# A change to a kernel

A Trainium2 kernel in raw Bass. Each change is traced through the code before it is run; then its result is given, and at the end why.

## The inputs

From the reference program:

~~~python
kernel_name = 'mk_cond_resid_d1_seqx_r4_ac04f9'
~~~

The reference program's inputs, by name, type and shape:

~~~text
x: float32 [32, 64, 1024]
cond_512: float32 [32, 128]
L0_cond_weights: float32 [4, 64, 64, 3]
L0_cond_biases: float32 [4, 64]
L0_cond_mod_w: float32 [4, 64, 128]
L0_cond_mod_b: float32 [4, 64]
~~~

## The kernel

This version passes the check below. Parts that the changes do not touch are left out, as marked.

~~~python
from contextlib import ExitStack
import concourse.bass as bass
from concourse import mybir
F32 = mybir.dt.float32
F32R = mybir.dt.float32r
ACT = mybir.ActivationFunctionType
ALU = mybir.AluOpType
AX_X = mybir.AxisListType.X
P = 128
PASSES = ((0, 0), (0, 1), (1, 0))
BLUR = (1, 3, 3, 1)
BLURS = (1, 6, 15, 20, 15, 6, 1)
EYES = (0, 3, 6, 15, 20)
V_S0, V_A0, V_B0, V_E1, V_E2, V_D3, V_C, V_SB1, V_SB2, NVEC = range(10)
def modulated_conv_kernel(nc, x, cond, weights, biases, mod_w, mod_b, out):
    B, C, L = x.shape
    LAYERS, _, _, K = weights.shape
    STYLE = cond.shape[1]
    PAIRS = B // 2
    HALF = L // 2
    SCALE2 = 1.0 / (C * K * K)
    SCALE = float(SCALE2 ** 0.5)
    EPS = 1e-8
    BP = B + 2
    XW = L + 12
    NXS = HALF + 6
    NJ = (HALF + 4) // 2
    NM = HALF - 2
    NR, NA, NF, NH = 3, 2, 5, 7
    EDGE = 3
    ctx = ExitStack()
    with ctx:
        def sb(name, shape, dt=F32):
            return ctx.enter_context(nc.sbuf_tensor(name, shape, dt))
        def ps(name, shape):
            return ctx.enter_context(nc.psum_tensor(name, shape, F32))
        def sem(name):
            return ctx.enter_context(nc.semaphore(name))
        def per_slot(make, name, *a):
            return [make(f"{name}{s}", *a) for s in range(2)]
        ident = sb("ident", [P, P])
        wn = sb("wn", [C, LAYERS, C, K])
        mwn = sb("mwn", [P, 2, STYLE])
        cn = sb("cn", [B, STYLE])
        bn = sb("bn", [LAYERS, 2, C])
        biases2 = sb("biases2", [P, 2, LAYERS])
        mbias, bias = biases2[:, 0], biases2[:, 1]
        mwT = sb("mwT", [P, LAYERS, 2, C])
        cT = sb("cT", [P, B])
        style = sb("style", [P, LAYERS, B])
        style2 = sb("style2", [P, LAYERS, B])
        wsq = sb("wsq", [C, LAYERS, C, K])
        wsum = sb("wsum", [C, LAYERS, C])
        wsumT = sb("wsumT", [C, LAYERS, 2, C])
# ... lines 55 to 59 left out
        vec = sb("vec", [P, NVEC, BP])
        eyes = sb("eyes", [C, len(EYES), C])
        F_st = sb("F_st", [P, NF, C])
        V_st = sb("V_st", [P, 2, P])
        V_hl = sb("V_hl", [P, 2, 2, P], F32R)
        G_mv = sb("G_mv", [P, NA, C])
        w0T = sb("w0T", [P, K, C])
        w0_st = sb("w0_st", [P, 2, P])
# ... lines 68 to 71 left out
        z_st = sb("z_st", [P, 3, P])
        o_st = sb("o_st", [P, 3, C])
        xe = sb("xe", [C, 2, B, 8])
        xse = sb("xse", [C, 2, B, 8])
        x0e = sb("x0e", [C, 2, B, 7])
        ye = sb("ye", [P, 2, B, 6])
        ze = sb("ze", [P, 2, B, 5])
# ... lines 79 to 81 left out
        xin = [per_slot(sb, f"xin{par}_", [P, XW]) for par in range(2)]
# ... lines 83 to 91 left out
        p_l0 = per_slot(ps, "p_l0", [P, 2, 512])
        p_out = per_slot(ps, "p_out", [P, 512])
        p_R = ps("p_R", [P, 512])
        p_H = ps("p_H", [P, 512])
        zeroed = sem("zeroed")
        ident_made = sem("ident_made")
        eyes_made = sem("eyes_made")
        w_loaded = sem("w_loaded")
        mw_loaded = sem("mw_loaded")
        cond_loaded = sem("cond_loaded")
        b_loaded = sem("b_loaded")
        e_loaded = sem("e_loaded")
        x_loaded = [per_slot(sem, f"x_loaded{par}_") for par in range(2)]
        put = {n: sem(f"put_{n}") for n in ("styleT", "w02T", "wsumT", "style", "demod", "FT", "oT",
                                            "x0e", "ye", "ze", "oe", "zc", "oc")}
        copied = {n: sem(f"copied_{n}") for n in ("styleT", "w0_st", "w0h", "G_mv", "F_st", "Vh", "w02T", "o_st")}
        made = {n: sem(f"made_{n}") for n in ("wsum", "wsumT", "style2", "dt", "s0", "vec", "V", "w0l", "y_st",
                                              "zc", "xse", "x0e", "ye", "ze", "yc", "c", "oe")}
        pool_step = sem("pool_step")
        dve_step = sem("dve_step")
        act_step = sem("act_step")
# ... lines 113 to 132 left out
        def wait(eng, s, value):
            if not isinstance(value, int) or value > 0:
                eng.wait_ge(s, value)
        def col(v, n, lo=0, hi=P):
            return vec[lo:hi, v, bass.ds(n, 1)]
        block = ctx.enter_context(nc.Block())
        @block.gpsimd
        def _(pool):
            pool.dma_start(cn[:], cond).then_inc(cond_loaded, 16)
            pool.dma_start(bn[:, 0, :], mod_b).then_inc(b_loaded, 16)
            pool.dma_start(bn[:, 1, :], biases).then_inc(b_loaded, 16)
            for par in range(2):
                for s in range(2):
                    pool.memset(xin[par][s][:, 0:2], 0.0).then_inc(zeroed, 1)
                    pool.memset(xin[par][s][:, L:XW], 0.0).then_inc(zeroed, 1)
            pool.memset(ident[:], 0.0).then_inc(zeroed, 1)
            pool.memset(eyes[:], 0.0).then_inc(zeroed, 1)
            pool.wait_ge(zeroed, 10)
            pool.affine_select(out=ident[:], in_=ident[:], compare_op=ALU.not_equal, fill=1.0, base=0,
                               pattern=[[-1, P]], channel_multiplier=1).then_inc(ident_made, 1)
            for e, v in enumerate(EYES[1:], 1):
                pool.affine_select(out=eyes[:, e], in_=eyes[:, e], compare_op=ALU.not_equal, fill=float(v), base=0,
                                   pattern=[[-1, C]], channel_multiplier=1).then_inc(eyes_made, 1)
            for t in (w0_st, vec, V_st, z_st, xe, x0e, ye, ze):
                pool.memset(t[:], 0.0).then_inc(zeroed, 1)
            pool.wait_ge(w_loaded, 16)
            pool.wait_ge(zeroed, 18)
            V = [wn[:, 2, :, K - 1 - b] for b in range(K)]
            for rows, places in ((0, ((0, 0, 0), (1, 0, 2), (1, C, 1))), (C, ((0, 0, 1), (0, C, 0), (1, C, 2)))):
                if rows:
                    pool.wait_ge(pool_step, 3)
                for st, cols, k in places:
                    pool.tensor_copy(V_st[rows:rows + C, st, cols:cols + C], V[k]).then_inc(pool_step, 1)
            pool.wait_ge(pool_step, 6)
            count = 18
            for s in range(2):
                for rows, block in ((slice(0, C), NH), (slice(C, P), 0)):
                    pool.wait_ge(zeroed, count)
                    pool.memset(H_st[s][rows, :, block, :].bitcast(F32), 0.0).then_inc(zeroed, 1)
                    count += 1
            pool.wait_ge(zeroed, count)
            pool.wait_ge(made["s0"], 1)
            pool.wait_ge(e_loaded, 32)
            for side in range(2):
                pool.tensor_tensor(xse[:, side], xe[:, side],
                                   vec[0:C, V_S0, 0:B].unsqueeze(2).to_broadcast([C, B, 8]), ALU.mult)\
                    .then_inc(made["xse"], 1)
            pool.wait_ge(made["oe"], 1)
            def put_edges(p):
                for s in range(2):
                    wait(pool, stored[s], 16 * p)
                    n = p * 2 + s
                    pool.tensor_copy(ot[s][:, 0:EDGE], oe[:, bass.ds(n, 1), 0, :].rearrange("c a n -> c (a n)"))\
                        .then_inc(edge_put[s], 1)
                    pool.tensor_copy(ot[s][:, L - EDGE:L], oe[:, bass.ds(n, 1), 1, :].rearrange("c a n -> c (a n)"))\
                        .then_inc(edge_put[s], 1)
            put_edges(0)
            with pool.Fori(1, PAIRS) as p:
                put_edges(p)
        @block.sync
        def _(sp):
            sp.dma_start(mwn[:], mod_w.rearrange("(t l) c s -> (l c) t s", t=2)).then_inc(mw_loaded, 16)
            sp.dma_start(wn[:], weights.rearrange("l o i k -> o l i k")).then_inc(w_loaded, 16)
            def load(s, p, par):
                n = p * 2 + s
                wait(sp, xl_made[s], p - 1)
                wait(sp, xr_made[s], p - 1)
                src = x[bass.ds(n, 1), :, :].rearrange("a c l -> (a c) l")
                sp.dma_start(xin[par][s][0:C, 2:2 + L], src).then_inc(x_loaded[par][s], 16)
                sp.dma_start(xin[par][s][C:P, 1:1 + L], src).then_inc(x_loaded[par][s], 16)
            def place_H(p):
                wait(sp, Hl_made, p + 1)
                wait(sp, main_done[1], p)
                sp.dma_start(H_st[1][0:C, :, 0:NH, :].bitcast(F32), H_hl[C:P].bitcast(F32)).then_inc(H_placed[1], 16)
                sp.dma_start(H_st[1][C:P, :, 1:NH + 1, :].bitcast(F32), H_hl[C:P].bitcast(F32)).then_inc(H_placed[1], 16)
            def store(s, p):
                n = p * 2 + s
                wait(sp, out_made[s], 2 * (p + 1))
                wait(sp, edge_put[s], 2 * (p + 1))
                dst = out[bass.ds(n, 1), :, :].rearrange("a c l -> (a c) l")
                sp.dma_start(dst, ot[s][:]).then_inc(stored[s], 16)
            sp.wait_ge(zeroed, 8)
            load(0, 0, 0)
            load(1, 0, 0)
            load(0, 1, 1)
            load(1, 1, 1)
            sp.wait_ge(zeroed, 15)
            sp.dma_start(xe[:, 0, :, 1:8], x[:, :, 0:7].rearrange("b c n -> c b n")).then_inc(e_loaded, 16)
            sp.dma_start(xe[:, 1, :, 0:7], x[:, :, L - 7:L].rearrange("b c n -> c b n")).then_inc(e_loaded, 16)
            place_H(0)
            def turn(p, par):
                load(0, p + 2, par)
                store(0, p)
                load(1, p + 2, par)
                place_H(p + 1)
                store(1, p)
            load(0, 2, 0)
            load(1, 2, 0)
            place_H(1)
            store(0, 0)
            store(1, 0)
            turn(1, 1)
            with sp.Fori(1, PAIRS // 2 - 1) as i:
                turn(i * 2, 0)
                turn(i * 2 + 1, 1)
            p = PAIRS - 2
            store(0, p)
            place_H(p + 1)
            store(1, p)
            for s in range(2):
                store(s, PAIRS - 1)
            for s in range(2):
                sp.wait_ge(stored[s], 16 * PAIRS)
        @block.tensor
        def _(pe):
            pe.wait_ge(ident_made, 1)
            pe.wait_ge(mw_loaded, 16)
            pe.wait_ge(cond_loaded, 16)
            for t in range(2):
                pe.transpose(p_l0[0][:, 0, t * P:(t + 1) * P], mwn[:, t, :], ident[:])
            pe.transpose(p_l0[0][:, 0, 2 * P:2 * P + B], cn[:], ident[0:B, 0:B]).then_inc(put["styleT"], 1)
            pe.wait_ge(b_loaded, 32)
            for j in range(2):
                b0 = LAYERS * B + j * LAYERS
                for h in range(2):
                    pe.matmul(p_l0[0][h * C:(h + 1) * C, 1, b0:b0 + LAYERS], bn[:, j, :], ident[0:LAYERS, 0:LAYERS],
                              start=True, stop=True)
            pe.wait_ge(copied["styleT"], 1)
            for l in range(LAYERS):
                ins = pe.matmul(p_l0[0][:, 1, l * B:(l + 1) * B], mwT[:, l].rearrange("p a c -> p (a c)"), cT[:],
                                start=True, stop=True)
            ins.then_inc(put["style"], 1)
            pe.wait_ge(w_loaded, 16)
            for l in (0, 2):
                for k in range(K):
                    c0 = (l // 2 * K + k) * C
                    for h in range(2):
                        ins = pe.matmul(p_out[0][h * C:(h + 1) * C, c0:c0 + C], wn[:, l, :, k], ident[0:C, 0:C],
                                        start=True, stop=True)
            pe.wait_ge(zeroed, 10)
            for h, block, k in ((0, 0, 2), (1, 0, None), (0, 1, 0), (1, 1, 1)):
                c0 = (2 * K + block) * C
                ins = pe.matmul(p_out[0][h * C:(h + 1) * C, c0:c0 + C], wn[:, 3, :, 0 if k is None else k],
                                eyes[:, 0] if k is None else ident[0:C, 0:C], start=True, stop=True)
            ins.then_inc(put["w02T"], 1)
            pe.wait_ge(made["wsum"], 1)
            for l in range(LAYERS):
                ins = pe.transpose(p_l0[1][0:C, 0, l * C:(l + 1) * C], wsum[:, l, :], ident[0:C, 0:C])
            ins.then_inc(put["wsumT"], 1)
            eye = {v: eyes[:, e] for e, v in enumerate(EYES)}
            eye[1] = ident[0:C, 0:C]
            def blurred(bank, layer, blur, stacks):
                for m in range(stacks):
                    for j in range(K):
                        for h in range(2):
                            c = 2 * m + h
                            terms = [(k, blur[c - k]) for k in range(K) if 0 <= c - k < len(blur)] or [(0, 0)]
                            if j < len(terms):
                                k, v = terms[j]
                                ins = pe.matmul(bank[h * C:(h + 1) * C, m * C:(m + 1) * C], wn[:, layer, :, k],
                                                eye[v], start=(j == 0), stop=(j == len(terms) - 1),
                                                skip_group_check=True)
                return ins
            pe.wait_ge(eyes_made, 4)
            blurred(p_out[1], 3, BLUR, 3).then_inc(put["oT"], 1)
            pe.wait_ge(made["wsumT"], 1)
            pe.wait_ge(made["style2"], 1)
            for l in range(LAYERS):
                ins = pe.matmul(p_l0[1][:, 1, l * B:(l + 1) * B], wsumT[:, l].rearrange("p a c -> p (a c)"),
                                style2[0:C, l, :], start=True, stop=True)
            ins.then_inc(put["demod"], 1)
            def compose_R(p):
                for s in range(2):
                    wait(pe, Al_made[s], p + 1)
                    wait(pe, R_evac[s], p)
                for q, (a, b) in enumerate(PASSES):
                    for st in range(2):
                        ins = pe.matmul(p_R[:, st * 2 * C:(st + NA) * 2 * C], V_hl[:, a, st, :],
                                        A_sb[:, b].rearrange("p a s c -> p (a s c)"),
                                        start=(q == 0 and st == 0), stop=(q == 2 and st == 1),
                                        skip_group_check=True)
                ins.then_inc(R_done, 1)
            def compose_H(p):
                wait(pe, Hl_made, p)
                wait(pe, R_evac[0], p + 1)
                wait(pe, R_evac[1], p + 1)
                for c in range(NF):
                    for s in range(2):
                        ins = pe.matmul(p_H[s * C:(s + 1) * C, c * C:(c + NR) * C], F_st[:, c, :],
                                        R_sb[s][:].rearrange("p a c -> p (a c)"), start=(c == 0), stop=(c == NF - 1),
                                        skip_group_check=True)
                ins.then_inc(H_done, 1)
            def layer0(s, p):
                wait(pe, xl_made[s], p + 1)
                wait(pe, x0_evac[s], p)
                for bank in range(2):
                    for q, (a, b) in enumerate(PASSES):
                        for st in range(2):
                            e0 = bank * NJ + st
                            ins = pe.matmul(p_l0[s][:, bank, 0:NJ], w0_hl[:, a, st, :], xs[s][:, b, e0:e0 + NJ],
                                            start=(q == 0 and st == 0), stop=(q == 2 and st == 1))
                ins.then_inc(l0_done[s], 1)
            def main(s, p):
                if s == 0:
                    wait(pe, H_placed[0], 2 * (p + 1))
                else:
                    wait(pe, H_placed[1], 32 * (p + 1))
                wait(pe, x0l_made[s], p + 1)
                wait(pe, out_made[s], 2 * p)
                for q, (a, b) in enumerate(PASSES):
                    for t in range(4):
                        blk = NH - 1 - 2 * t
                        ins = pe.matmul(p_out[s][:, 0:NM],
                                        H_st[s][:, a, blk:blk + 2, :].rearrange("p a c -> p (a c)"),
                                        x0[s][:, b, t:t + NM], start=(q == 0 and t == 0), stop=(q == 2 and t == 3))
                ins.then_inc(main_done[s], 1)
            pe.wait_ge(made["w0l"], 1)
            pe.wait_ge(made["style2"], 1)
            pe.wait_ge(copied["styleT"], 1)
            layer0(0, 0)
            pe.wait_ge(made["dt"], 1)
            layer0(1, 0)
            pe.wait_ge(made["V"], 1)
            compose_R(0)
            blurred(p_H, 1, BLURS, NF).then_inc(put["FT"], 1)
            pe.wait_ge(copied["w02T"], 1)
            pe.wait_ge(made["yc"], 1)
            for k in range(3):
                ins = pe.matmul(p_out[0][:, 0:B], z_st[:, k, :], yc[:], start=(k == 0), stop=(k == 2))
            ins.then_inc(put["zc"], 1)
            pe.wait_ge(copied["F_st"], 1)
            compose_H(0)
            compose_R(1)
            pe.wait_ge(made["zc"], 1)
            pe.wait_ge(copied["o_st"], 1)
            for k in range(3):
                ins = pe.matmul(p_out[1][0:C, 0:B], o_st[:, k, :], zc[:], start=(k == 0), stop=(k == 2))
            ins.then_inc(put["oc"], 1)
            layer0(0, 1)
            pe.wait_ge(zeroed, 22)
            p_e = p_l0[1][:, 0]
            def edge_x0():
                pe.wait_ge(made["xse"], 2)
                pe.wait_ge(x0_evac[1], 1)
                for k in range(K):
                    ins = pe.matmul(p_e[0:C, 0:2 * B * 6], w0T[0:C, k, :], xse[:, :, :, k:k + 6],
                                    start=(k == 0), stop=(k == K - 1))
                ins.then_inc(put["x0e"], 1)
            def edge_y():
                pe.wait_ge(made["x0e"], 1)
                pe.wait_ge(made["y_st"], 1)
                for k in range(K):
                    c = 4 - 2 * k
                    ins = pe.matmul(p_e[:, 0:2 * B * 5], y_st[:, c:c + 2, :].rearrange("p a c -> p (a c)"),
                                    x0e[:, :, :, k:k + 5], start=(k == 0), stop=(k == K - 1))
                ins.then_inc(put["ye"], 1)
            def edge_z():
                pe.wait_ge(made["ye"], 1)
                pe.wait_ge(Hl_made, 2)
                for k in range(3):
                    ins = pe.matmul(p_H[:, 0:2 * B * 4], z_st[:, k, :], ye[:, :, :, k:k + 4],
                                    start=(k == 0), stop=(k == 2))
                ins.then_inc(put["ze"], 1)
            def edge_out():
                pe.wait_ge(made["ze"], 1)
                for k in range(3):
                    ins = pe.matmul(p_H[0:C, 0:2 * B * EDGE], o_st[:, k, :], ze[:, :, :, k:k + EDGE],
                                    start=(k == 0), stop=(k == 2))
                ins.then_inc(put["oe"], 1)
            def turn(p):
                main(0, p)
                compose_R(p + 1)
                layer0(0, p + 1)
                compose_H(p + 1)
                main(1, p)
                layer0(1, p + 1)
# ... lines 409 to 411 left out
            edge_y()
            pe.wait_ge(made["c"], 1)
            main(1, 0)
            edge_z()
# ... lines 416 to 422 left out
        def _(act):
            def copy(o, a, signal=act_step):
                act.activation(o, a, ACT.Copy).then_inc(signal, 1)
            act.wait_ge(zeroed, 1)
            act.activation(sqrt_warm[:], xin[0][0][:, 0:1], ACT.Sqrt)
            act.wait_ge(put["styleT"], 1)
            copy(cT[:], p_l0[0][:, 0, 2 * P:2 * P + B])
            for h in range(2):
                copy(mwT[:, :, h, :], p_l0[0][:, 0, 0:2 * P].rearrange("p (l c) -> p l c", c=C),
                     copied["styleT"] if h else act_step)
            act.wait_ge(zeroed, 11)
            act.wait_ge(put["w02T"], 1)
            wT = p_out[0][:, 0:3 * C].rearrange("p (k c) -> p k c", c=C)
            copy(w0_st[0:C, 0, 0:C], wT[0:C, 0])
            copy(w0_st[C:P, 0, 0:C], wT[C:P, 1])
# ... lines 438 to 440 left out
            copy(w0_st[C:P, 1, C:P], wT[C:P, 2], copied["w0_st"])
            act.wait_ge(copied["w0_st"], 1)
            copy(w0_hl[:, 0], w0_st[:], copied["w0h"])
            def split_x(s, p, par, use):
                wait(act, x_loaded[par][s], 32 * (use + 1))
                wait(act, l0_done[s], p)
                act.activation(xs[s][:, 0, 0:NXS - 1], xin[par][s][:, 0:2 * NXS - 2:2], ACT.Copy,
                               scale=col(V_S0, p * 2 + s)).then_inc(xh_made[s], 1)
            def make_A(s, p):
                wait(act, R_done, p)
                act.activation(A_sb[:, 0, :, s], G_mv[:], ACT.Copy, scale=col(V_E2, p * 2 + s)).then_inc(Ah_made[s], 1)
            def evac_R(s, p):
                wait(act, R_done, p + 1)
                wait(act, H_done, p)
                act.activation(R_sb[s][:], p_R[:, 0:NR * 2 * C].rearrange("p (a s c) -> p a s c", s=2, c=C)[:, :, s],
                               ACT.Copy, scale=col(V_E1, p * 2 + s)).then_inc(R_evac[s], 1)
            def evac_x0(s, p):
                wait(act, l0_done[s], p + 1)
                wait(act, x0l_made[s], p)
                n = p * 2 + s
                act.activation(x0f[s][:], p_l0[s][:, :, 0:NJ], ACT.Identity, scale=col(V_A0, n),
                               bias=col(V_B0, n)).then_inc(x0_evac[s], 1)
            def evac_H(p):
                wait(act, H_done, p + 1)
                wait(act, H_placed[0], 2 * p)
                wait(act, H_placed[1], 32 * p)
                act.activation(H_hl[:, 0], p_H[:, 0:NH * C].rearrange("p (a c) -> p a c", c=C), ACT.Copy)\
                   .then_inc(Hh_made, 1)
            def residual(s, p, par):
                wait(act, out_made[s], 2 * (p - 1))
                act.activation(xr[par][s][:], xin[par][s][0:C, 2:2 + L], ACT.Identity, bias=col(V_C, p * 2 + s, 0, C))\
                   .then_inc(xr_made[s], 1)
            act.wait_ge(made["s0"], 1)
            split_x(0, 0, 0, 0)
            split_x(1, 0, 0, 0)
            copy(G_mv[:], p_out[0][:, 2 * K * C:(2 * K + NA) * C].rearrange("p (a c) -> p a c", c=C), copied["G_mv"])
            act.wait_ge(put["oT"], 1)
            act.activation(o_st[:], p_out[1][:, 0:3 * C].rearrange("p (a c) -> p a c", c=C), ACT.Copy,
                           scale=0.125).then_inc(copied["o_st"], 1)
            act.wait_ge(made["dt"], 1)
            act.activation(dq[:], dt_[:], ACT.Sqrt).then_inc(sqrt_done, 1)
            act.wait_ge(pool_step, 6)
            copy(V_hl[:, 0], V_st[:], copied["Vh"])
            act.wait_ge(zeroed, 14)
            copy(w0T[:], wT)
            w2T = p_out[0][:, 3 * C:6 * C].rearrange("p (k c) -> p k c", c=C)
            copy(z_st[C:P, 0, 0:C], w2T[C:P, 0])
            copy(z_st[0:C, 1, 0:C], w2T[0:C, 1])
            copy(z_st[0:C, 1, C:P], w2T[0:C, 0])
            copy(z_st[C:P, 1, 0:C], w2T[C:P, 2])
            copy(z_st[C:P, 1, C:P], w2T[C:P, 1])
            copy(z_st[0:C, 2, C:P], w2T[0:C, 2], copied["w02T"])
            act.wait_ge(made["vec"], 1)
            act.wait_ge(copied["G_mv"], 1)
            make_A(0, 0)
            make_A(1, 0)
            evac_x0(0, 0)
            evac_R(0, 0)
            evac_R(1, 0)
            make_A(0, 1)
            make_A(1, 1)
            act.wait_ge(put["FT"], 1)
            act.activation(F_st[:], p_H[:, 0:NF * C].rearrange("p (a c) -> p a c", c=C), ACT.Copy,
                           scale=1.0 / 32).then_inc(copied["F_st"], 1)
            evac_x0(1, 0)
            split_x(0, 1, 1, 0)
# ... lines 507 to 512 left out
            split_x(1, 1, 1, 0)
            act.wait_ge(made["c"], 1)
            residual(0, 0, 0)
            residual(1, 0, 0)
# ... lines 517 to 520 left out
            def turn(p, par, use):
                split_x(0, p + 1, 1 - par, use)
                evac_R(0, p + 1)
                evac_R(1, p + 1)
                make_A(0, p + 2)
                make_A(1, p + 2)
                evac_x0(0, p + 1)
                split_x(1, p + 1, 1 - par, use)
                residual(0, p + 1, 1 - par)
                evac_H(p + 1)
                residual(1, p + 1, 1 - par)
                evac_x0(1, p + 1)
# ... lines 533 to 536 left out
        def _(dve):
            n_step = [0]
            def step(ins, name=None):
                if name:
                    ins.then_inc(made[name], 1)
                    last[0] = (made[name], 1)
                else:
                    n_step[0] += 1
                    ins.then_inc(dve_step, 1)
                    last[0] = (dve_step, n_step[0])
            last = [None]
            def then():
                dve.wait_ge(*last[0])
            def tt(o, a, b, op, name=None):
                step(dve.tensor_tensor(o, a, b, op), name)
            def ts(o, a, s1, s2=None, op0=ALU.mult, op1=ALU.bypass, name=None):
                if s2 is None:
                    step(dve.tensor_scalar(o, a, s1, None, op0), name)
                else:
                    step(dve.tensor_scalar(o, a, s1, s2, op0, op1), name)
            def stt(o, a, s1, b, op0, op1, name=None):
                step(dve.scalar_tensor_tensor(out=o, in0=a, scalar=s1, in1=b, op0=op0, op1=op1), name)
            dve.wait_ge(w_loaded, 16)
            tt(wsq[:], wn[:], wn[:], ALU.mult)
            then()
            step(dve.tensor_reduce(wsum[:], wsq[:], AX_X, ALU.add), "wsum")
            dve.wait_ge(put["style"], 1)
            dve.wait_ge(zeroed, 12)
            ts(biases2[:].rearrange("p j l -> p (j l)"), p_l0[0][:, 1, LAYERS * B:LAYERS * (B + 2)], 1.0)
            then()
            tt(style[:], p_l0[0][:, 1, 0:LAYERS * B].rearrange("p (l b) -> p l b", b=B),
# ... lines 568 to 570 left out
            tt(style2[:], style[:], style[:], ALU.mult, "style2")
            dve.wait_ge(put["wsumT"], 1)
            for h in range(2):
                ts(wsumT[:, :, h, :], p_l0[1][0:C, 0, 0:LAYERS * C].rearrange("p (l c) -> p l c", c=C), 1.0,
                   name="wsumT" if h else None)
            def make_A(s, p):
                wait(dve, Ah_made[s], p + 1)
                dve.scalar_tensor_tensor(out=A_sb[:, 1, :, s], in0=G_mv[:], scalar=col(V_E2, p * 2 + s),
                                         in1=A_sb[:, 0, :, s].bitcast(F32), op0=ALU.mult, op1=ALU.subtract)\
                    .then_inc(Al_made[s], 1)
            def split_x(s, p, par):
                wait(dve, xh_made[s], p + 1)
                dve.scalar_tensor_tensor(out=xs[s][:, 1, 0:NXS - 1], in0=xin[par][s][:, 0:2 * NXS - 2:2],
                                         scalar=col(V_S0, p * 2 + s), in1=xs[s][:, 0, 0:NXS - 1].bitcast(F32),
                                         op0=ALU.mult, op1=ALU.subtract).then_inc(xl_made[s], 1)
            def split_x0(s, p):
                wait(dve, x0_evac[s], p + 1)
                wait(dve, main_done[s], p)
                src = x0f[s][:].rearrange("p a j -> p (a j)")
                dve.tensor_copy(x0[s][:, 0, :], src).then_inc(x0h_made[s], 1)
                dve.wait_ge(x0h_made[s], p + 1)
                dve.tensor_tensor(x0[s][:, 1, :], src, x0[s][:, 0, :].bitcast(F32), ALU.subtract)\
                    .then_inc(x0l_made[s], 1)
            def evac_H(p):
                wait(dve, Hh_made, p + 1)
                dve.tensor_tensor(H_hl[:, 1], p_H[:, 0:NH * C].rearrange("p (a c) -> p a c", c=C),
                                  H_hl[:, 0].bitcast(F32), ALU.subtract).then_inc(Hl_made, 1)
                dve.wait_ge(Hl_made, p + 1)
                wait(dve, main_done[0], p)
                for h in range(2):
                    dve.tensor_copy(H_st[0][h * C:(h + 1) * C, :, h:h + NH, :], H_hl[0:C].bitcast(F32))\
                       .then_inc(H_placed[0], 1)
            def finish(s, p, par):
                wait(dve, main_done[s], p + 1)
                wait(dve, xr_made[s], p + 1)
                wait(dve, stored[s], 16 * p)
                n = p * 2 + s
                k = NM - 1
                for h, (m0, c0) in enumerate(((1, EDGE + 1), (0, EDGE))):
                    cols = slice(c0, c0 + 2 * k - 1, 2)
                    dve.scalar_tensor_tensor(out=ot[s][:, cols], in0=p_out[s][h * C:(h + 1) * C, m0:m0 + k],
                                             scalar=col(V_D3, n, h * C, (h + 1) * C), in1=xr[par][s][:, cols],
                                             op0=ALU.mult, op1=ALU.add).then_inc(out_made[s], 1)
            dve.wait_ge(copied["w0h"], 1)
            tt(w0_hl[:, 1], w0_st[:], w0_hl[:, 0].bitcast(F32), ALU.subtract, "w0l")
            split_x(0, 0, 0)
            split_x(1, 0, 0)
            dve.wait_ge(put["demod"], 1)
            ts(dt_[:], p_l0[1][:, 1, 0:LAYERS * B].rearrange("p (l b) -> p l b", b=B), SCALE2, EPS,
               ALU.mult, ALU.add, "dt")
            dve.wait_ge(sqrt_done, 1)
            step(dve.reciprocal(dr[:], dq[:]))
            then()
            tt(da[:], dr[:], dr[:], ALU.mult)
# ... lines 625 to 634 left out
            ts(vec[:, V_B0, 0:B], dm[:, 1, :], bias[:, 0:1], name="vec")
            dve.wait_ge(copied["Vh"], 1)
            tt(V_hl[:, 1], V_st[:], V_hl[:, 0].bitcast(F32), ALU.subtract, "V")
            make_A(0, 0)
# ... lines 639 to 648 left out
            def bc(v, rows, width):
                return vec[rows, v, 0:B].unsqueeze(2).to_broadcast([rows.stop - rows.start, B, width])
            lo, all_ = slice(0, C), slice(0, P)
            split_x(0, 1, 1)
            dve.wait_ge(put["zc"], 1)
            tt(zc[:], p_out[0][:, 0:B], vec[:, V_E2, 0:B], ALU.mult)
            then()
            tt(zc[:], zc[:], vec[:, V_SB2, 0:B], ALU.add, "zc")
            evac_H(0)
            dve.wait_ge(put["oc"], 1)
            tt(vec[0:C, V_C, 0:B], p_out[1][0:C, 0:B], vec[0:C, V_D3, 0:B], ALU.mult)
            then()
# ... lines 661 to 672 left out
            tt(u[3], u[3], w[0], ALU.add)
            then()
            ts(y_st[:], u_st[:], 0.25, name="y_st")
            dve.wait_ge(zeroed, 18)
            def edge(dst, src, rows, width, scale, offset, name, times=1.0):
                d = [dst[:, side, :, 1 - side:1 - side + width] for side in range(2)]
                for side in range(2):
                    a = src[rows, side * B * width:(side + 1) * B * width].rearrange("p (b n) -> p b n", n=width)
                    tt(d[side], a, bc(scale, rows, width), ALU.mult)
                then()
                for side in range(2):
                    stt(d[side], bc(offset, rows, width), times, d[side], ALU.mult, ALU.add,
                        name if side and name else None)
            p_e = p_l0[1][:, 0]
            def edge_x0():
                dve.wait_ge(put["x0e"], 1)
                edge(x0e, p_e, lo, 6, V_A0, V_B0, "x0e")
            def edge_y():
                dve.wait_ge(put["ye"], 1)
                edge(ye, p_e, all_, 5, V_E1, V_SB1, None, 2.0)
                then()
                stt(ye[0:C, 0, :, 1], vec[0:C, V_SB1, 0:B], -0.25, ye[0:C, 0, :, 1], ALU.mult, ALU.add)
                stt(ye[C:P, 1, :, 4], vec[C:P, V_SB1, 0:B], -0.25, ye[C:P, 1, :, 4], ALU.mult, ALU.add, "ye")
            def edge_z():
                dve.wait_ge(put["ze"], 1)
                edge(ze, p_H, all_, 4, V_E2, V_SB2, "ze")
            def edge_out():
                dve.wait_ge(put["oe"], 1)
                for op in range(3):
                    for side in range(2):
                        d = oe[:, :, side, :]
                        if op == 0:
                            a = p_H[0:C, side * B * EDGE:(side + 1) * B * EDGE]
                            tt(d, a.rearrange("p (b n) -> p b n", n=EDGE), bc(V_D3, lo, EDGE), ALU.mult)
                        elif op == 1:
                            ts(d, d, bias[0:C, 3:4], op0=ALU.add)
                        else:
                            first = 4 if side else 1
                            tt(d, d, xe[:, side, :, first:first + EDGE], ALU.add, "oe" if side else None)
                    if op < 2:
                        then()
            def turn(p, par):
                split_x(0, p + 1, 1 - par)
                finish(0, p, par)
                make_A(0, p + 2)
                make_A(1, p + 2)
                split_x(1, p + 1, 1 - par)
                split_x0(0, p + 1)
                evac_H(p + 1)
                finish(1, p, par)
                split_x0(1, p + 1)
# ... lines 724 to 740 left out
_INS = ["x", "cond_512", "L0_cond_weights", "L0_cond_biases", "L0_cond_mod_w", "L0_cond_mod_b"]
def kernel(**inputs):
# ... lines 743 to 748 left out
    for name in _INS:
        a = _np.ascontiguousarray(inputs[name])
        arrays[f"in_{name}_dram"] = a
        args.append(nc.dram_tensor(f"in_{name}_dram", a.shape, _mybir.dt.from_np(a.dtype), kind="ExternalInput").ap())
    shape = inputs["x"].shape
    args.append(nc.dram_tensor("out_0_dram", shape, _mybir.dt.float32, kind="ExternalOutput").ap())
# ... lines 755 to 758 left out
~~~

## The check

Each version is built for the chip and then run in the instruction-level simulator with its race detector on. The run must end, and the outputs must be finite and agree with the reference within bounds. A version can fail by a data race, a semaphore race, a deadlock, NaN or inf, wrong values, a read of memory that it has not written, or a refusal by the build. The simulator fills memory that was never written with NaN and refuses most reads of bytes that still belong to an earlier tile.

## Change 1, to the kernel above

~~~diff
--- before.py
+++ after.py
@@ -93,6 +93,7 @@
         p_out = per_slot(ps, "p_out", [P, 512])
         p_R = ps("p_R", [P, 512])
         p_H = ps("p_H", [P, 512])
+        padded = sem("padded")
         zeroed = sem("zeroed")
         ident_made = sem("ident_made")
         eyes_made = sem("eyes_made")
@@ -102,9 +103,9 @@
         b_loaded = sem("b_loaded")
         e_loaded = sem("e_loaded")
         x_loaded = [per_slot(sem, f"x_loaded{par}_") for par in range(2)]
-        put = {n: sem(f"put_{n}") for n in ("styleT", "w02T", "wsumT", "style", "demod", "FT", "oT",
+        put = {n: sem(f"put_{n}") for n in ("styleT", "w0T", "w2T", "wsumT", "style", "demod", "GT", "FT", "oT",
                                             "x0e", "ye", "ze", "oe", "zc", "oc")}
-        copied = {n: sem(f"copied_{n}") for n in ("styleT", "w0_st", "w0h", "G_mv", "F_st", "Vh", "w02T", "o_st")}
+        copied = {n: sem(f"copied_{n}") for n in ("styleT", "w0_st", "w0T", "w0h", "G_mv", "F_st", "Vh", "w2T", "o_st")}
         made = {n: sem(f"made_{n}") for n in ("wsum", "wsumT", "style2", "dt", "s0", "vec", "V", "w0l", "y_st",
                                               "zc", "xse", "x0e", "ye", "ze", "yc", "c", "oe")}
         pool_step = sem("pool_step")
@@ -138,25 +139,19 @@
         block = ctx.enter_context(nc.Block())
         @block.gpsimd
         def _(pool):
-            pool.dma_start(cn[:], cond).then_inc(cond_loaded, 16)
-            pool.dma_start(bn[:, 0, :], mod_b).then_inc(b_loaded, 16)
-            pool.dma_start(bn[:, 1, :], biases).then_inc(b_loaded, 16)
-            for par in range(2):
-                for s in range(2):
-                    pool.memset(xin[par][s][:, 0:2], 0.0).then_inc(zeroed, 1)
-                    pool.memset(xin[par][s][:, L:XW], 0.0).then_inc(zeroed, 1)
             pool.memset(ident[:], 0.0).then_inc(zeroed, 1)
             pool.memset(eyes[:], 0.0).then_inc(zeroed, 1)
-            pool.wait_ge(zeroed, 10)
+            pool.wait_ge(zeroed, 2)
             pool.affine_select(out=ident[:], in_=ident[:], compare_op=ALU.not_equal, fill=1.0, base=0,
                                pattern=[[-1, P]], channel_multiplier=1).then_inc(ident_made, 1)
             for e, v in enumerate(EYES[1:], 1):
                 pool.affine_select(out=eyes[:, e], in_=eyes[:, e], compare_op=ALU.not_equal, fill=float(v), base=0,
                                    pattern=[[-1, C]], channel_multiplier=1).then_inc(eyes_made, 1)
-            for t in (w0_st, vec, V_st, z_st, xe, x0e, ye, ze):
+            for t in (z_st, xe, x0e, ye, ze):
                 pool.memset(t[:], 0.0).then_inc(zeroed, 1)
             pool.wait_ge(w_loaded, 16)
-            pool.wait_ge(zeroed, 18)
+            pool.wait_ge(zeroed, 7)
+            pool.wait_ge(padded, 11)
             V = [wn[:, 2, :, K - 1 - b] for b in range(K)]
             for rows, places in ((0, ((0, 0, 0), (1, 0, 2), (1, C, 1))), (C, ((0, 0, 1), (0, C, 0), (1, C, 2)))):
                 if rows:
@@ -164,7 +159,7 @@
                 for st, cols, k in places:
                     pool.tensor_copy(V_st[rows:rows + C, st, cols:cols + C], V[k]).then_inc(pool_step, 1)
             pool.wait_ge(pool_step, 6)
-            count = 18
+            count = 7
             for s in range(2):
                 for rows, block in ((slice(0, C), NH), (slice(C, P), 0)):
                     pool.wait_ge(zeroed, count)
@@ -211,12 +206,12 @@
                 wait(sp, edge_put[s], 2 * (p + 1))
                 dst = out[bass.ds(n, 1), :, :].rearrange("a c l -> (a c) l")
                 sp.dma_start(dst, ot[s][:]).then_inc(stored[s], 16)
-            sp.wait_ge(zeroed, 8)
+            sp.wait_ge(padded, 8)
             load(0, 0, 0)
             load(1, 0, 0)
             load(0, 1, 1)
             load(1, 1, 1)
-            sp.wait_ge(zeroed, 15)
+            sp.wait_ge(zeroed, 4)
             sp.dma_start(xe[:, 0, :, 1:8], x[:, :, 0:7].rearrange("b c n -> c b n")).then_inc(e_loaded, 16)
             sp.dma_start(xe[:, 1, :, 0:7], x[:, :, L - 7:L].rearrange("b c n -> c b n")).then_inc(e_loaded, 16)
             place_H(0)
@@ -251,37 +246,43 @@
             for t in range(2):
                 pe.transpose(p_l0[0][:, 0, t * P:(t + 1) * P], mwn[:, t, :], ident[:])
             pe.transpose(p_l0[0][:, 0, 2 * P:2 * P + B], cn[:], ident[0:B, 0:B]).then_inc(put["styleT"], 1)
+            pe.wait_ge(copied["styleT"], 1)
+            for l in range(LAYERS):
+                ins = pe.matmul(p_l0[0][:, 1, l * B:(l + 1) * B], mwT[:, l].rearrange("p a c -> p (a c)"), cT[:],
+                                start=True, stop=True)
             pe.wait_ge(b_loaded, 32)
             for j in range(2):
                 b0 = LAYERS * B + j * LAYERS
                 for h in range(2):
-                    pe.matmul(p_l0[0][h * C:(h + 1) * C, 1, b0:b0 + LAYERS], bn[:, j, :], ident[0:LAYERS, 0:LAYERS],
-                              start=True, stop=True)
-            pe.wait_ge(copied["styleT"], 1)
-            for l in range(LAYERS):
-                ins = pe.matmul(p_l0[0][:, 1, l * B:(l + 1) * B], mwT[:, l].rearrange("p a c -> p (a c)"), cT[:],
-                                start=True, stop=True)
+                    ins = pe.matmul(p_l0[0][h * C:(h + 1) * C, 1, b0:b0 + LAYERS], bn[:, j, :],
+                                    ident[0:LAYERS, 0:LAYERS], start=True, stop=True)
             ins.then_inc(put["style"], 1)
-            pe.wait_ge(w_loaded, 16)
-            for l in (0, 2):
-                for k in range(K):
-                    c0 = (l // 2 * K + k) * C
-                    for h in range(2):
-                        ins = pe.matmul(p_out[0][h * C:(h + 1) * C, c0:c0 + C], wn[:, l, :, k], ident[0:C, 0:C],
-                                        start=True, stop=True)
-            pe.wait_ge(zeroed, 10)
-            for h, block, k in ((0, 0, 2), (1, 0, None), (0, 1, 0), (1, 1, 1)):
-                c0 = (2 * K + block) * C
-                ins = pe.matmul(p_out[0][h * C:(h + 1) * C, c0:c0 + C], wn[:, 3, :, 0 if k is None else k],
-                                eyes[:, 0] if k is None else ident[0:C, 0:C], start=True, stop=True)
-            ins.then_inc(put["w02T"], 1)
             pe.wait_ge(made["wsum"], 1)
             for l in range(LAYERS):
                 ins = pe.transpose(p_l0[1][0:C, 0, l * C:(l + 1) * C], wsum[:, l, :], ident[0:C, 0:C])
             ins.then_inc(put["wsumT"], 1)
+            def taps_transposed(l, c0):
+                for k in range(K):
+                    for h in range(2):
+                        ins = pe.matmul(p_out[0][h * C:(h + 1) * C, c0 + k * C:c0 + (k + 1) * C], wn[:, l, :, k],
+                                        ident[0:C, 0:C], start=True, stop=True)
+                return ins
+            taps_transposed(0, 0).then_inc(put["w0T"], 1)
+            pe.wait_ge(made["wsumT"], 1)
+            pe.wait_ge(made["style2"], 1)
+            for l in range(LAYERS):
+                ins = pe.matmul(p_l0[1][:, 1, l * B:(l + 1) * B], wsumT[:, l].rearrange("p a c -> p (a c)"),
+                                style2[0:C, l, :], start=True, stop=True)
+            ins.then_inc(put["demod"], 1)
+            pe.wait_ge(zeroed, 2)
+            for h, block, k in ((0, 0, 2), (1, 0, None), (0, 1, 0), (1, 1, 1)):
+                c0 = block * C
+                ins = pe.matmul(p_out[1][h * C:(h + 1) * C, c0:c0 + C], wn[:, 3, :, 0 if k is None else k],
+                                eyes[:, 0] if k is None else ident[0:C, 0:C], start=True, stop=True)
+            ins.then_inc(put["GT"], 1)
             eye = {v: eyes[:, e] for e, v in enumerate(EYES)}
             eye[1] = ident[0:C, 0:C]
-            def blurred(bank, layer, blur, stacks):
+            def blurred(bank, first, layer, blur, stacks):
                 for m in range(stacks):
                     for j in range(K):
                         for h in range(2):
@@ -289,18 +290,10 @@
                             terms = [(k, blur[c - k]) for k in range(K) if 0 <= c - k < len(blur)] or [(0, 0)]
                             if j < len(terms):
                                 k, v = terms[j]
-                                ins = pe.matmul(bank[h * C:(h + 1) * C, m * C:(m + 1) * C], wn[:, layer, :, k],
+                                ins = pe.matmul(bank[h * C:(h + 1) * C, (first + m) * C:(first + m + 1) * C], wn[:, layer, :, k],
                                                 eye[v], start=(j == 0), stop=(j == len(terms) - 1),
                                                 skip_group_check=True)
                 return ins
-            pe.wait_ge(eyes_made, 4)
-            blurred(p_out[1], 3, BLUR, 3).then_inc(put["oT"], 1)
-            pe.wait_ge(made["wsumT"], 1)
-            pe.wait_ge(made["style2"], 1)
-            for l in range(LAYERS):
-                ins = pe.matmul(p_l0[1][:, 1, l * B:(l + 1) * B], wsumT[:, l].rearrange("p a c -> p (a c)"),
-                                style2[0:C, l, :], start=True, stop=True)
-            ins.then_inc(put["demod"], 1)
             def compose_R(p):
                 for s in range(2):
                     wait(pe, Al_made[s], p + 1)
@@ -352,10 +345,15 @@
             layer0(0, 0)
             pe.wait_ge(made["dt"], 1)
             layer0(1, 0)
+            pe.wait_ge(copied["w0T"], 1)
+            taps_transposed(2, K * C).then_inc(put["w2T"], 1)
+            pe.wait_ge(eyes_made, 4)
+            pe.wait_ge(copied["G_mv"], 1)
+            blurred(p_out[1], NA, 3, BLUR, 3).then_inc(put["oT"], 1)
             pe.wait_ge(made["V"], 1)
             compose_R(0)
-            blurred(p_H, 1, BLURS, NF).then_inc(put["FT"], 1)
-            pe.wait_ge(copied["w02T"], 1)
+            blurred(p_H, 0, 1, BLURS, NF).then_inc(put["FT"], 1)
+            pe.wait_ge(copied["w2T"], 1)
             pe.wait_ge(made["yc"], 1)
             for k in range(3):
                 ins = pe.matmul(p_out[0][:, 0:B], z_st[:, k, :], yc[:], start=(k == 0), stop=(k == 2))
@@ -369,14 +367,16 @@
                 ins = pe.matmul(p_out[1][0:C, 0:B], o_st[:, k, :], zc[:], start=(k == 0), stop=(k == 2))
             ins.then_inc(put["oc"], 1)
             layer0(0, 1)
-            pe.wait_ge(zeroed, 22)
+            pe.wait_ge(zeroed, 11)
             p_e = p_l0[1][:, 0]
             def edge_x0():
                 pe.wait_ge(made["xse"], 2)
                 pe.wait_ge(x0_evac[1], 1)
                 for k in range(K):
-                    ins = pe.matmul(p_e[0:C, 0:2 * B * 6], w0T[0:C, k, :], xse[:, :, :, k:k + 6],
-                                    start=(k == 0), stop=(k == K - 1))
+                    for side in range(2):
+                        ins = pe.matmul(p_e[side * C:(side + 1) * C, 0:B * 6], w0T[0:C, k, :],
+                                        xse[:, side, :, k:k + 6], start=(k == 0), stop=(k == K - 1),
+                                        skip_group_check=True)
                 ins.then_inc(put["x0e"], 1)
             def edge_y():
                 pe.wait_ge(made["x0e"], 1)
@@ -396,8 +396,10 @@
             def edge_out():
                 pe.wait_ge(made["ze"], 1)
                 for k in range(3):
-                    ins = pe.matmul(p_H[0:C, 0:2 * B * EDGE], o_st[:, k, :], ze[:, :, :, k:k + EDGE],
-                                    start=(k == 0), stop=(k == 2))
+                    for side in range(2):
+                        ins = pe.matmul(p_H[side * C:(side + 1) * C, 0:B * EDGE], o_st[:, k, :],
+                                        ze[:, side, :, k:k + EDGE], start=(k == 0), stop=(k == 2),
+                                        skip_group_check=True)
                 ins.then_inc(put["oe"], 1)
             def turn(p):
                 main(0, p)
@@ -423,15 +425,18 @@
         def _(act):
             def copy(o, a, signal=act_step):
                 act.activation(o, a, ACT.Copy).then_inc(signal, 1)
-            act.wait_ge(zeroed, 1)
+            act.dma_start(cn[:], cond).then_inc(cond_loaded, 16)
+            act.dma_start(bn[:, 0, :], mod_b).then_inc(b_loaded, 16)
+            act.dma_start(bn[:, 1, :], biases).then_inc(b_loaded, 16)
+            act.wait_ge(padded, 1)
             act.activation(sqrt_warm[:], xin[0][0][:, 0:1], ACT.Sqrt)
             act.wait_ge(put["styleT"], 1)
             copy(cT[:], p_l0[0][:, 0, 2 * P:2 * P + B])
             for h in range(2):
                 copy(mwT[:, :, h, :], p_l0[0][:, 0, 0:2 * P].rearrange("p (l c) -> p l c", c=C),
                      copied["styleT"] if h else act_step)
-            act.wait_ge(zeroed, 11)
-            act.wait_ge(put["w02T"], 1)
+            act.wait_ge(padded, 9)
+            act.wait_ge(put["w0T"], 1)
             wT = p_out[0][:, 0:3 * C].rearrange("p (k c) -> p k c", c=C)
             copy(w0_st[0:C, 0, 0:C], wT[0:C, 0])
             copy(w0_st[C:P, 0, 0:C], wT[C:P, 1])
@@ -473,28 +478,30 @@
             act.wait_ge(made["s0"], 1)
             split_x(0, 0, 0, 0)
             split_x(1, 0, 0, 0)
-            copy(G_mv[:], p_out[0][:, 2 * K * C:(2 * K + NA) * C].rearrange("p (a c) -> p a c", c=C), copied["G_mv"])
-            act.wait_ge(put["oT"], 1)
-            act.activation(o_st[:], p_out[1][:, 0:3 * C].rearrange("p (a c) -> p a c", c=C), ACT.Copy,
-                           scale=0.125).then_inc(copied["o_st"], 1)
+            copy(w0T[:], wT, copied["w0T"])
+            act.wait_ge(put["GT"], 1)
+            copy(G_mv[:], p_out[1][:, 0:NA * C].rearrange("p (a c) -> p a c", c=C), copied["G_mv"])
             act.wait_ge(made["dt"], 1)
             act.activation(dq[:], dt_[:], ACT.Sqrt).then_inc(sqrt_done, 1)
             act.wait_ge(pool_step, 6)
             copy(V_hl[:, 0], V_st[:], copied["Vh"])
-            act.wait_ge(zeroed, 14)
-            copy(w0T[:], wT)
+            act.wait_ge(made["vec"], 1)
+            act.wait_ge(copied["G_mv"], 1)
+            make_A(0, 0)
+            make_A(1, 0)
+            evac_x0(0, 0)
+            act.wait_ge(zeroed, 3)
+            act.wait_ge(put["w2T"], 1)
             w2T = p_out[0][:, 3 * C:6 * C].rearrange("p (k c) -> p k c", c=C)
             copy(z_st[C:P, 0, 0:C], w2T[C:P, 0])
             copy(z_st[0:C, 1, 0:C], w2T[0:C, 1])
             copy(z_st[0:C, 1, C:P], w2T[0:C, 0])
             copy(z_st[C:P, 1, 0:C], w2T[C:P, 2])
             copy(z_st[C:P, 1, C:P], w2T[C:P, 1])
-            copy(z_st[0:C, 2, C:P], w2T[0:C, 2], copied["w02T"])
-            act.wait_ge(made["vec"], 1)
-            act.wait_ge(copied["G_mv"], 1)
-            make_A(0, 0)
-            make_A(1, 0)
-            evac_x0(0, 0)
+            copy(z_st[0:C, 2, C:P], w2T[0:C, 2], copied["w2T"])
+            act.wait_ge(put["oT"], 1)
+            act.activation(o_st[:], p_out[1][:, NA * C:(NA + 3) * C].rearrange("p (a c) -> p a c", c=C), ACT.Copy,
+                           scale=0.125).then_inc(copied["o_st"], 1)
             evac_R(0, 0)
             evac_R(1, 0)
             make_A(0, 1)
@@ -556,12 +563,18 @@
                     step(dve.tensor_scalar(o, a, s1, s2, op0, op1), name)
             def stt(o, a, s1, b, op0, op1, name=None):
                 step(dve.scalar_tensor_tensor(out=o, in0=a, scalar=s1, in1=b, op0=op0, op1=op1), name)
+            for par in range(2):
+                for s in range(2):
+                    dve.memset(xin[par][s][:, 0:2], 0.0).then_inc(padded, 1)
+                    dve.memset(xin[par][s][:, L:XW], 0.0).then_inc(padded, 1)
+            for t in (w0_st, vec, V_st):
+                dve.memset(t[:], 0.0).then_inc(padded, 1)
             dve.wait_ge(w_loaded, 16)
             tt(wsq[:], wn[:], wn[:], ALU.mult)
             then()
             step(dve.tensor_reduce(wsum[:], wsq[:], AX_X, ALU.add), "wsum")
             dve.wait_ge(put["style"], 1)
-            dve.wait_ge(zeroed, 12)
+            dve.wait_ge(padded, 10)
             ts(biases2[:].rearrange("p j l -> p (j l)"), p_l0[0][:, 1, LAYERS * B:LAYERS * (B + 2)], 1.0)
             then()
             tt(style[:], p_l0[0][:, 1, 0:LAYERS * B].rearrange("p (l b) -> p l b", b=B),
@@ -614,10 +627,10 @@
             dve.wait_ge(copied["w0h"], 1)
             tt(w0_hl[:, 1], w0_st[:], w0_hl[:, 0].bitcast(F32), ALU.subtract, "w0l")
             split_x(0, 0, 0)
-            split_x(1, 0, 0)
             dve.wait_ge(put["demod"], 1)
             ts(dt_[:], p_l0[1][:, 1, 0:LAYERS * B].rearrange("p (l b) -> p l b", b=B), SCALE2, EPS,
                ALU.mult, ALU.add, "dt")
+            split_x(1, 0, 0)
             dve.wait_ge(sqrt_done, 1)
             step(dve.reciprocal(dr[:], dq[:]))
             then()
@@ -673,37 +686,41 @@
             tt(u[3], u[3], w[0], ALU.add)
             then()
             ts(y_st[:], u_st[:], 0.25, name="y_st")
-            dve.wait_ge(zeroed, 18)
+            dve.wait_ge(zeroed, 7)
             def edge(dst, src, rows, width, scale, offset, name, times=1.0):
                 d = [dst[:, side, :, 1 - side:1 - side + width] for side in range(2)]
                 for side in range(2):
-                    a = src[rows, side * B * width:(side + 1) * B * width].rearrange("p (b n) -> p b n", n=width)
-                    tt(d[side], a, bc(scale, rows, width), ALU.mult)
+                    tt(d[side], src(side, width), bc(scale, rows, width), ALU.mult)
                 then()
                 for side in range(2):
                     stt(d[side], bc(offset, rows, width), times, d[side], ALU.mult, ALU.add,
                         name if side and name else None)
+            def one_after_the_other(bank):
+                return lambda side, width: bank[:, side * B * width:(side + 1) * B * width]\
+                    .rearrange("p (b n) -> p b n", n=width)
+            def one_below_the_other(bank):
+                return lambda side, width: bank[side * C:(side + 1) * C, 0:B * width]\
+                    .rearrange("p (b n) -> p b n", n=width)
             p_e = p_l0[1][:, 0]
             def edge_x0():
                 dve.wait_ge(put["x0e"], 1)
-                edge(x0e, p_e, lo, 6, V_A0, V_B0, "x0e")
+                edge(x0e, one_below_the_other(p_e), lo, 6, V_A0, V_B0, "x0e")
             def edge_y():
                 dve.wait_ge(put["ye"], 1)
-                edge(ye, p_e, all_, 5, V_E1, V_SB1, None, 2.0)
+                edge(ye, one_after_the_other(p_e), all_, 5, V_E1, V_SB1, None, 2.0)
                 then()
                 stt(ye[0:C, 0, :, 1], vec[0:C, V_SB1, 0:B], -0.25, ye[0:C, 0, :, 1], ALU.mult, ALU.add)
                 stt(ye[C:P, 1, :, 4], vec[C:P, V_SB1, 0:B], -0.25, ye[C:P, 1, :, 4], ALU.mult, ALU.add, "ye")
             def edge_z():
                 dve.wait_ge(put["ze"], 1)
-                edge(ze, p_H, all_, 4, V_E2, V_SB2, "ze")
+                edge(ze, one_after_the_other(p_H), all_, 4, V_E2, V_SB2, "ze")
             def edge_out():
                 dve.wait_ge(put["oe"], 1)
                 for op in range(3):
                     for side in range(2):
                         d = oe[:, :, side, :]
                         if op == 0:
-                            a = p_H[0:C, side * B * EDGE:(side + 1) * B * EDGE]
-                            tt(d, a.rearrange("p (b n) -> p b n", n=EDGE), bc(V_D3, lo, EDGE), ALU.mult)
+                            tt(d, one_below_the_other(p_H)(side, EDGE), bc(V_D3, lo, EDGE), ALU.mult)
                         elif op == 1:
                             ts(d, d, bias[0:C, 3:4], op0=ALU.add)
                         else:
~~~

### Trace

**1. Hunks in order.**
- New semaphore `padded`; `put`/`copied` names `w02T` become `w0T`, `w2T`, and `put["GT"]` is added.
- Pool loses the three small DMAs and the memsets of `xin`, `w0_st`, `vec`, `V_st`; its counts become 2, 7 and `count = 7`.
- SP waits on `padded` 8 and `zeroed` 4.
- PE: bias matmuls follow style matmuls. The w0 taps go first, demod moves earlier, `GT` goes to `p_out[1]`, w2 taps go later, and `blurred` gains `first`.
- PE edge matmuls for x0e and out put side 1 on partitions C:P of `p_l0[1]` bank 0 and `p_H`.
- ACT issues the small DMAs. Copies of `w0T`, `G_mv`, `z_st`, `o_st` are reordered.
- DVE does 11 memsets, delays `split_x(1, 0, 0)`, and reads the edges through two lambdas.

**2. Does every `zeroed` threshold name the right memset?**
Pool order is ident 1, eyes 2, z_st 3, xe 4, x0e 5, ye 6, ze 7, then four H_st memsets, 8 to 11. ACT waits for 3 before writing `z_st`. SP waits for 4 before DMA into `xe`. DVE waits for 7 before the edges. PE waits for 11 before `main`. The H loop waits for 7, 8, 9, 10, and finally 11. PE reads `eyes[:, 0]` after 2, and the affine selects touch only e of 1 to 4. All printed counts agree.

**3. Does every `padded` threshold?**
The DVE order is eight `xin` pieces, w0_st 9, vec 10, V_st 11. SP waits for 8 before its loads. ACT waits for 1 before reading `xin[0][0][:, 0:1]`; the DMA columns start at 2 or 1, so column 0 is untouched by it. ACT waits for 9 before writing `w0_st`, DVE for 10 before it can write `vec`, and Pool for 11 before `V_st`. All increments come from one engine, which the Trainium skill describes as a strict FIFO. ACT reading the pads in `split_x` is ordered through `x_loaded`, issued after SP saw 8.

**4. Do the moved DMAs lose a wait?**
`cn` and `bn` have no other writer. PE waits for `cond_loaded` 16, and for `b_loaded` 32, which needs both full increments. A DMA from ACT is legal. ACT issues them before its first semaphore wait, so nothing on PE can hold them back.

**5. Removed PE wait on `w_loaded`: who covers `wn`?**
The first PE reader is now `taps_transposed(0, 0)`, after `pe.wait_ge(made["wsum"], 1)`. DVE produced wsum after `dve.wait_ge(w_loaded, 16)`, so the DMA is ordered by that chain.

**6. Bias and style.**
Bias matmuls now start after `copied["styleT"]` and sit in bank 1, at columns from `LAYERS * B`. The increment is on the last bias matmul, and PE matmuls complete in order. DVE reads both parts after `put["style"]`. No gap results.

**7. Can PE write `p_out[0]` while ACT reads it?**
w0 taps fill columns 0:192. ACT reads `wT` into `w0_st`, then `copy(w0T[:], wT, copied["w0T"])`. PE waits for this before writing 192:384. The `w0T` increment is on ACT's last reader of `wT`, and ACT is FIFO. ACT waits for `put["w2T"]` before reading the upper columns. PE waits for `copied["w2T"]` before the zc matmuls reuse columns from 0. The old GT traffic is no longer in this bank. Every exchange is closed in both directions.

**8. `p_out[1]`.**
GT fills blocks 0 and 1, columns 0:128, matching NA = 2. ACT waits for `put["GT"]` and copies `G_mv`. PE waits for `copied["G_mv"]` before `blurred(p_out[1], NA, ...)`, which fills columns 128:320, inside 512. ACT reads `NA * C:(NA + 3) * C`, the same range, after `put["oT"]`. The next writer, the oc matmuls, waits for `copied["o_st"]`. In `blurred`, h = 0 and 1 lie in different quadrants and each block finishes before the next start in its quadrants, so clearing flags harms no open sum.

**9. `p_l0[1]`.**
The wsumT transposes write bank 0; DVE reads and signals `wsumT`. Demod then writes bank 1 and DVE reads it before `dt`. `layer0(1, 0)` waits for `dt`, later than both reads.

**10. Can the new order form a cycle?**
- PE through wsumT, w0 taps, demod and GT needs only DVE's wsum, wsumT and style2, all produced before DVE waits for `w0h`.
- ACT's `w0h` needs `put["w0T"]`, issued before demod. DVE then makes w0l and `split_x(0, 0, 0)`; PE runs `layer0(0, 0)`.
- DVE makes `dt` after `put["demod"]`, then `split_x(1, 0, 0)`, whose `xh_made[1]` came from ACT before its `w0T` copy. `layer0(1, 0)` can run.
- ACT passes GT, dt, Vh, vec, make_A and `evac_x0(0, 0)`, which needs only `l0_done[0]` 1. It then waits for w2T. PE reaches w2T needing only `copied["w0T"]`, already given.
- oT needs `eyes_made` 4 and `G_mv`. Then `compose_R(0)` needs V and Al, both fed before ACT stalls on w2T. `evac_R` needs `R_done` 1.

DVE lines 639 to 648 are left out, so the exact place of `yc` is not visible. No printed wait closes a cycle.

**11. Edge x0.**
For each k, side 0 writes rows 0:64 and side 1 rows 64:128 at columns 0:B*6; the moving operand is `[C, B, 6]` and matches. The groups interleave, but lie in different quadrants, which the Trainium skill's PSUM page says are independent. Starts at k = 0 and stops at K-1 therefore accumulate properly. Is `w0T` ready? PE already waited for `copied["w0T"]`.

**12. DVE side.**
`one_below_the_other(p_e)` reads `bank[side * C:(side + 1) * C, 0:B * width]`, matching the matmul, and writes `x0e[:, side]` on partitions 0:C. Only this input is PSUM; `vec` is the sole SBUF tensor input, so the two-SBUF-input quadrant hazard does not arise. `finish` uses the same kind of partition shift. edge_y then overwrites all of `p_e` after `made["x0e"]`, which follows both reads.

**13. Edge out.**
Rows C:P of `p_H` are newly written. Their last reader is edge_z on DVE, covered by `made["ze"]`. DVE reads after `put["oe"]` and multiplies by `V_D3` on rows lo, right because side 1's rows are channels 0:C again. The wait before p_H is next reused is in omitted lines; rows 0:C already needed it, and DVE's side 1 product precedes the `oe` signal.

**14. Remaining reads.**
`z_st` reaches PE through `copied["w2T"]`, `o_st` through `copied["o_st"]`, `V_st` reaches ACT through `pool_step` 6, and `x0e`'s untouched borders are zeroed before 7. No name is read unmade in printed lines.

**15. Weighing.**
No fault was found. The riskiest new access is the GT and oT sharing of `p_out[1]`, closed by `pe.wait_ge(copied["G_mv"], 1)`. Next is reuse of `p_out[0]`, closed by `pe.wait_ge(copied["w0T"], 1)`. Residual doubt lies in the omitted lines. The forecast is a pass.

Verdict before the run: it passes the check (chance of passing: 90 in 100).

### Result

The version passed the check.

## Why change 1 passed

A near version failed with a data race:

~~~text
PsumBankConflict: PSUM bank conflict (core 0): Activation READ(p_out0) and the earlier PE WRITE(p_out0) both use PSUM bank 4, partitions 0-31, and nothing orders them: the earlier instruction is PE instruction #58 and engine Activation is only synchronized with PE instructions through #41.
Prior Instruction I-393 :  PE Matmult out=[dt.float32@p_out0_set+320:[[512, 64], [1, 64]]] in=[dt.float32@ident_set:[[128, 64], [1, 64]], dt.float32@wn_set+386:[[768, 64], [3, 64]]] start_tensor_calc=True stop_tensor_calc=True tile_size=(64, 64) tile_position=(0, 0) 
[cut]
~~~

From that version to this one:

~~~diff
--- before.py
+++ after.py
@@ -106,5 +106,5 @@
         put = {n: sem(f"put_{n}") for n in ("styleT", "w0T", "w2T", "wsumT", "style", "demod", "GT", "FT", "oT",
                                             "x0e", "ye", "ze", "oe", "zc", "oc")}
-        copied = {n: sem(f"copied_{n}") for n in ("styleT", "w0_st", "w0h", "G_mv", "F_st", "Vh", "w02T", "o_st")}
+        copied = {n: sem(f"copied_{n}") for n in ("styleT", "w0_st", "w0T", "w0h", "G_mv", "F_st", "Vh", "w2T", "o_st")}
         made = {n: sem(f"made_{n}") for n in ("wsum", "wsumT", "style2", "dt", "s0", "vec", "V", "w0l", "y_st",
                                               "zc", "xse", "x0e", "ye", "ze", "yc", "c", "oe")}
@@ -346,11 +346,13 @@
             pe.wait_ge(made["dt"], 1)
             layer0(1, 0)
+            pe.wait_ge(copied["w0T"], 1)
             taps_transposed(2, K * C).then_inc(put["w2T"], 1)
             pe.wait_ge(eyes_made, 4)
+            pe.wait_ge(copied["G_mv"], 1)
             blurred(p_out[1], NA, 3, BLUR, 3).then_inc(put["oT"], 1)
             pe.wait_ge(made["V"], 1)
             compose_R(0)
             blurred(p_H, 0, 1, BLURS, NF).then_inc(put["FT"], 1)
-            pe.wait_ge(copied["w02T"], 1)
+            pe.wait_ge(copied["w2T"], 1)
             pe.wait_ge(made["yc"], 1)
             for k in range(3):
@@ -477,4 +479,5 @@
             split_x(0, 0, 0, 0)
             split_x(1, 0, 0, 0)
+            copy(w0T[:], wT, copied["w0T"])
             act.wait_ge(put["GT"], 1)
             copy(G_mv[:], p_out[1][:, 0:NA * C].rearrange("p (a c) -> p a c", c=C), copied["G_mv"])
@@ -489,5 +492,4 @@
             evac_x0(0, 0)
             act.wait_ge(zeroed, 3)
-            copy(w0T[:], wT)
             act.wait_ge(put["w2T"], 1)
             w2T = p_out[0][:, 3 * C:6 * C].rearrange("p (k c) -> p k c", c=C)
@@ -497,5 +499,5 @@
             copy(z_st[C:P, 1, 0:C], w2T[C:P, 2])
             copy(z_st[C:P, 1, C:P], w2T[C:P, 1])
-            copy(z_st[0:C, 2, C:P], w2T[0:C, 2], copied["w02T"])
+            copy(z_st[0:C, 2, C:P], w2T[0:C, 2], copied["w2T"])
             act.wait_ge(put["oT"], 1)
             act.activation(o_st[:], p_out[1][:, NA * C:(NA + 3) * C].rearrange("p (a c) -> p a c", c=C), ACT.Copy,
~~~

The easiest break is `p_out[0]`. PE now writes the layer 2 taps into it while ACT may still read the layer 0 taps for `w0T`. The columns differ, 192:384 against 0:192, but the bank is the same. The message states the rule: one bank, partitions 0-31, nothing ordering the two engines. The Trainium skill's PSUM page gives the same bank by quadrant rule.

`pe.wait_ge(copied["w0T"], 1)` keeps it right. ACT issues `copy(w0T[:], wT, copied["w0T"])` after its earlier `wT` reads, before waiting for `put["w2T"]`.

The near version had no such PE wait, and its `copy(w0T[:], wT)` stood just before `act.wait_ge(put["w2T"], 1)`. The named write is at column 320 = 192 + 2·64, reading `wn` offset 386 = 384 + 2: layer 2, tap 2, h = 0 of `taps_transposed(2, K * C)`. The ACT read is cut off, but it can only be that `w0T` copy: the `w0_st` copies precede `copied["w0h"]`, and so PE's `pe.wait_ge(made["w0l"], 1)`, and the later reads of `p_out[0]` follow `act.wait_ge(put["w2T"], 1)`.

Before change 1, all these `p_out[0]` setup matmuls preceded `put["w02T"]`, for which ACT waited before reading. The added `pe.wait_ge(copied["G_mv"], 1)` likewise orders the `G_mv` read before `blurred` in `p_out[1]`.

On a chip. No chip run of this version is shown, and a pass in the simulator leaves that open.

The trace in hindsight. The forecast was right. Step 7 decided it, naming the wait and its increment; step 8 closed the matching `p_out[1]` hand-over. Step 10 is false in "needs only DVE's wsum, wsumT and style2": the GT matmuls also follow `pe.wait_ge(zeroed, 2)`, met by Pool's two first memsets, so there is still no cycle. Step 12 is false in "overwrites all of `p_e`": edge_y writes columns `0:2 * B * 5`, that is 10·B, which covers the 6·B just read. Steps 10 and 13 rested partly on left-out lines, for `yc` and for the next use of `p_H`; the pass settles both for the simulator only.

To carry over. When setup matmuls are split so that later ones write a PSUM bank after another engine has begun reading it, check that PE waits for that engine's last earlier read of the bank, even where the columns are disjoint.
